# A change to a kernel

A Trainium2 kernel in raw Bass. Each change is traced through the code before it is run; then its result is given, and at the end why.

## The inputs

From the reference program:

~~~python
kernel_name = 'mk_audio_tower_d1_tok_audfeat256_r4_84e5c6'
~~~

The reference program's inputs, by name, type and shape:

~~~text
x: float32 [32, 256, 64]
L0_tok_w: float32 [64]
L0_tok_b: float32 [1]
L0_attn_Wq: float32 [64, 64]
L0_attn_bq: float32 [64]
L0_attn_Wk: float32 [64, 64]
L0_attn_bk: float32 [64]
L0_attn_Wv: float32 [64, 64]
L0_attn_bv: float32 [64]
L0_attn_Wo: float32 [64, 64]
L0_attn_bo: float32 [64]
L0_ffn_gamma: float32 [64]
L0_ffn_beta: float32 [64]
L0_ffn_Wr: float32 [64, 8]
L0_ffn_br: float32 [8]
L0_ffn_W1: float32 [8, 64, 128]
L0_ffn_b1: float32 [8, 128]
L0_ffn_W2: float32 [8, 128, 64]
L0_ffn_b2: float32 [8, 64]
~~~

## The kernel

This version passes the check below. Parts that the changes do not touch are left out, as marked.

~~~python
import concourse.bass as bass
from concourse import mybir
from concourse.alu_op_type import AluOpType as ALU
from contextlib import ExitStack
def audio_tower_kernel(
    nc: bass.Bass,
    x: bass.AP,
    tok_w: bass.AP,
    tok_b: bass.AP,
    Wq: bass.AP,
    bq: bass.AP,
    Wk: bass.AP,
# ... lines 13 to 26 left out
):
# ... lines 28 to 31 left out
    B, N, D = x.shape
    S = out.shape[1]
    P = 128
    T = N // P
    R = 2
    Q = S // R
    NE, HID = W1.shape[0], W1.shape[2]
    UB = 4
    UNITS = B // UB
    TU = UB * T
    C = 2 * S
    G = 4
    MB = 3
    VX = D + 2
    SCALE = float(D) ** -0.5
    EPS = 1e-5
    x_rows = x.rearrange("b (p t) d -> p b (t d)", t=T)
    out_rows = out.rearrange("b (p r) d -> p b (r d)", r=R)
    mixd = nc.dram_tensor("mixd", (UNITS, 2 * NE, C), fp32).ap()
    scored = nc.dram_tensor("scored", (UNITS, UB * N), fp32).ap()
# ... lines 52 to 55 left out
    with ctx:
        def sb(name, shape, dt=fp32):
            return ctx.enter_context(nc.sbuf_tensor(name, shape, dt))
        def sem(name):
            return ctx.enter_context(nc.semaphore(name))
        ident = sb("ident", [P, P])
# ... lines 62 to 64 left out
        tie = sb("tie", [P, 3, P])
        row_no = sb("row_no", [P, S])
        neg_half = sb("neg_half", [Q, 2 * G])
        falling = sb("falling", [Q, NE])
        w_bc = sb("w_bc", [P, D])
# ... lines 70 to 98 left out
        X = sb("X", [P, B, T * D])
        xw = [sb(f"xw{i}", [P, TU, D]) for i in range(2)]
        ssum = sb("ssum", [P, TU])
        score = [sb(f"score{i}", [P, TU]) for i in range(3)]
        scoreT = sb("scoreT", [TU, P])
        expneg = sb("expneg", [P, TU])
        one_plus = sb("one_plus", [P, TU])
        gate = [sb(f"gate{i}", [P, TU]) for i in range(2)]
        srow = [sb(f"srow{i}", [P, UB, N]) for i in range(2)]
        ahead = sb("ahead", [P, TU, N], bf16)
        pick = [sb(f"pick{i}", [P, TU, S]) for i in range(2)]
# ... lines 110 to 116 left out
        qT = sb("qT", [P, 2, S])
        kT = sb("kT", [P, 2, S])
        v = [sb(f"v{i}", [Q, 2, R, 2, VX]) for i in range(2)]
        nmax = [sb(f"nmax{i}", [Q, 2 * R]) for i in range(2)]
        E = [sb(f"E{i}", [Q, 2, R, S]) for i in range(2)]
# ... lines 122 to 127 left out
        ET = [sb(f"ET{i}", [Q, 2, R * S]) for i in range(2)]
# ... lines 129 to 153 left out
        PD = [ctx.enter_context(nc.psum_tensor(f"PD{i}", [P, 2, 512], fp32)) for i in range(4)]
        hT_ps = OT_ps = PD[0][:, 0, 0:C]
        scoreT_ps, rdenT_ps = PD[0][0:TU, 0, 0:P], PD[0][0:2 * G, 0, C:C + Q]
        tie_ps = PD[0][:, 1, 0:3 * P]
        rank_ps = [PD[0][:, 1, 3 * P + TU * i:3 * P + TU * (i + 1)] for i in range(2)]
        qk_ps, ET_ps = PD[1][:, :, 0:2 * S], PD[1][0:Q, :, 0:R * S]
        S_ps, v_ps = PD[2][0:Q, :, 0:R * S], PD[2][0:Q, :, 0:2 * R * VX]
        c_ps, var_ps, rstdT_ps = PD[3][:, 0, 0:C], PD[3][0:Q, 0, C:C + 2 * G], PD[3][0:2 * G, 0, C:C + Q]
        c2_ps, var2_ps, rstd2T_ps = PD[3][:, 1, 0:C], PD[3][0:Q, 1, C:C + 2 * G], PD[3][0:2 * G, 1, C:C + Q]
        hid_ps = [PD[2], PD[1]]
        y_ps = [PD[3][:, 0, 0:C], PD[0][:, 0, 0:C]]
        mT_ps = PD[0][0:2 * NE, 1, 0:C]
# ... lines 166 to 171 stand in the diff
        top1_s, pm1_s, pm2_s = (PD[0][0:Q, 1, 320 + 8 * i:328 + 8 * i] for i in range(3))
# ... lines 173 to 185 stand in the diff
        srow_in = [sem(f"srow_in{i}") for i in range(2)]
        hTp_ok, hT_ok = sem("hTp_ok"), sem("hT_ok")
        cp_ok, sq_ok, varp_ok, veps_ok, rstd_ok = sem("cp_ok"), sem("sq_ok"), sem("varp_ok"), sem("veps_ok"), sem("rstd_ok")
        rstdTp_ok, rstdT_ok, rstdd_ok, rb_in, z_ok = sem("rstdTp_ok"), sem("rstdT_ok"), sem("rstdd_ok"), sem("rb_in"), sem("z_ok")
        qkp_ok, vp_ok, q_ok, k_ok, v_ok = sem("qkp_ok"), sem("vp_ok"), sem("q_ok"), sem("k_ok"), sem("v_ok")
        S_ok, max_ok, exp_ok, ETp_ok, ET_ok, OTp_ok, OT_ok = (
            sem("S_ok"), sem("max_ok"), sem("exp_ok"), sem("ETp_ok"), sem("ET_ok"), sem("OTp_ok"), sem("OT_ok"))
        rd_step, rdenTp_ok, rdenT_ok, rdend_ok, rd_in, attn_ok, h1_ok = (
            sem("rd_step"), sem("rdenTp_ok"), sem("rdenT_ok"), sem("rdend_ok"), sem("rd_in"), sem("attn_ok"), sem("h1_ok"))
        c2p_ok, sq2_ok, var2p_ok, veps2_ok, rstd2_ok = sem("c2p_ok"), sem("sq2_ok"), sem("var2p_ok"), sem("veps2_ok"), sem("rstd2_ok")
        rstd2Tp_ok, rstd2T_ok, rstd2d_ok, rb2_in, u_ok = (
            sem("rstd2Tp_ok"), sem("rstd2T_ok"), sem("rstd2d_ok"), sem("rb2_in"), sem("u_ok"))
        lgp_ok, top, tanh_ok, mTp_ok, mT_ok, mixd_ok = (
            sem("lgp_ok"), sem("top"), sem("tanh_ok"), sem("mTp_ok"), sem("mT_ok"), sem("mixd_ok"))
        mb_in = [[sem(f"mb_in{i}_{h}") for h in range(2)] for i in range(MB)]
        TOP = 17
        hidp_ok, hid_ok, yp_ok, ye_ok, acc_ok = sem("hidp_ok"), sem("hid_ok"), sem("yp_ok"), sem("ye_ok"), sem("acc_ok")
        backp_ok, y_ok = sem("backp_ok"), sem("y_ok")
        stored = [sem(f"stored{i}") for i in range(4)]
        rb0_ok = sem("rb0_ok")
        last_ok, last_y_ok = [sem(f"last_ok{i}") for i in range(2)], sem("last_y_ok")
# ... lines 207 to 210 left out
        def tile(u):
            return slice(u * UB, (u + 1) * UB)
        def cols(pr, qt=0, n=1):
            c0 = pr * S + qt * Q
            return slice(c0, c0 + n * Q)
# ... lines 216 to 221 stand in the diff
                queue.wait_ge(ye_ok, NE * (n - MB + 1))
            e0, e1 = half * NE // 2, (half + 1) * NE // 2
            for i, p in enumerate(halves):
                queue.dma_start(mb[n % MB][p, e0:e1, :].rearrange("p e c -> p (e c)"),
                                mixd[n, i * NE + e0:i * NE + e1, :].rearrange("e c -> (e c)").partition_broadcast(D))\
# ... lines 227 to 235 stand in the diff
                sp.dma_start(bk_col[p, :], bk.unsqueeze(1)).then_inc(attn_in, 16)
            sp.dma_start(bv_col[:, :], bv.unsqueeze(1)).then_inc(attn_in, 16)
# ... lines 238 to 248 stand in the diff
            def spread(dst, line, done):
                for i, p in enumerate(halves):
                    sp.dma_start(dst[p, :], line[i * G:(i + 1) * G, :].rearrange("g q -> (g q)").partition_broadcast(D))\
                        .then_inc(done, 16)
            def write_std(u):
                sp.wait_ge(rstdT_ok, u)
                sp.dma_start(rstdd[u], rstdT[:, :]).then_inc(rstdd_ok, 16)
            def read_std(u):
                sp.wait_ge(rstdd_ok, 16 * u)
                sp.wait_ge(z_ok, u)
                spread(rbc, rstdd[u], rb_in)
            def write_den(u):
                sp.wait_ge(rdenT_ok, u + 1)
                sp.dma_start(rdend[u], rdenT[:, :]).then_inc(rdend_ok, 16)
            def read_den(u):
                sp.wait_ge(rdend_ok, 16 * (u + 1))
                if u >= 1:
                    sp.wait_ge(attn_ok, u)
                spread(rdbc, rdend[u], rd_in)
            def write_std2(u):
                sp.wait_ge(rstd2T_ok, u + 1)
                sp.dma_start(rstd2d[u], rstd2T[:, :]).then_inc(rstd2d_ok, 16)
            def read_std2(u):
                sp.wait_ge(rstd2d_ok, 16 * (u + 1))
                if u >= 1:
                    sp.wait_ge(u_ok, u)
                spread(rbc2, rstd2d[u], rb2_in)
            def write_mix(n):
                sp.wait_ge(mT_ok, n + 1)
                sp.dma_start(mixd[n], mT[:, :]).then_inc(mixd_ok, 16)
            def store(n):
                sp.wait_ge(y_ok, n + 1)
                sp.dma_start(out_rows[:, tile(n), :],
# ... lines 282 to 290 stand in the diff
                sp.dma_start(b2_nat[:, p], b2).then_inc(ffn_in, 16)
            write_scores(2)
            read_scores(2)
            for s in range(UNITS):
                if (u := unit(s, 4)) is not None:
                    write_std2(u)
                    read_std2(u)
                if s >= 1 and (u := unit(s, -2)) is not None:
                    write_scores(u)
                    read_scores(u)
# ... lines 301 to 335 left out
            for pr, done in enumerate((y_ok, last_y_ok)):
                sp.wait_ge(done, UNITS if pr == 0 else 1)
                b0 = (UNITS - 1) * UB + 2 * pr
                sp.dma_start(out_rows[:, b0:b0 + 2, :],
                             y[3][:, pr, :, :, :].rearrange("q p r d -> q p (r d)")).then_inc(stored[3], 16)
            for i in range(4):
                sp.wait_ge(stored[i], 16 * (UNITS // 4 + (i == 3)))
        @block.gpsimd
        def _(pool):
            pool.wait_ge(dve_prep, 1)
            pool.affine_select(out=tie[:, 0, :], in_=tie[:, 0, :], compare_op=ALU.is_gt, fill=0.0, base=1,
                               pattern=[[-1, P]], channel_multiplier=1).then_inc(pool_prep, 1)
            pool.affine_select(out=tie[:, 1:3, :], in_=tie[:, 1:3, :], compare_op=ALU.is_gt, fill=0.0, base=0,
                               pattern=[[0, 2], [-1, P]], channel_multiplier=1).then_inc(pool_prep, 1)
            pool.iota(row_no[:, :], pattern=[[1, R], [R, Q]], base=0, channel_multiplier=0,
                      allow_small_or_imprecise_dtypes=True).then_inc(pool_prep, 1)
            pool.affine_select(out=ident[:, :], in_=ident[:, :], compare_op=ALU.not_equal, fill=1.0,
# ... lines 353 to 355 left out
            pool.wait_ge(wbc_in, 16)
            def weigh(u):
                pool.wait_ge(x_in[u], 16)
                if u >= 2:
                    pool.wait_ge(sc_ok, 2 * (u - 2) + 1)
                pool.tensor_tensor(xw[u % 2][:, :, :], X[:, tile(u), :].rearrange("p b (t d) -> p (b t) d", d=D),
# ... lines 362 to 368 stand in the diff
                pool.wait_ge(veps_ok, u + 1)
                if u >= 1:
                    pool.wait_ge(rstdTp_ok, u)
                pool.tensor_tensor(rstd[:, :], veps[:, :], neg_half[:, :], ALU.pow).then_inc(rstd_ok, 1)
            def inverse_std2(u):
# ... lines 374 to 377 left out
            def scale_out(u):
# ... lines 379 to 382 left out
                pool.tensor_tensor(attn[:, :], OT[:, :], rdbc[:, :], ALU.mult).then_inc(attn_ok, 1)
            def gather(k):
                n, e = divmod(k, NE)
                pool.wait_ge(ye_ok, k + 1)
                if e == 0:
                    pool.wait_ge(h1_ok, n + 1)
                    if n >= 4:
                        pool.wait_ge(backp_ok, n - 3)
                else:
# ... lines 392 to 402 stand in the diff
                    apply_gate(u)
# ... lines 404 to 409 stand in the diff
                    inverse_std2(u)
            scale_out(UNITS - 3)
            inverse_std2(UNITS - 3)
            scale_out(UNITS - 2)
            for k in range(K - 4):
# ... lines 415 to 421 left out
            for i in range(4):
                pool.wait_ge(ye_ok, K - 3 + i)
                if i == 0:
                    pool.wait_ge(acc_ok, K - 4)
                else:
                    pool.wait_ge(last_ok[1], i)
                pool.tensor_tensor(acc[3][:, S:C], acc[3][:, S:C], ye[i][:, S:C], ALU.add).then_inc(last_ok[1], 1)
# ... lines 429 to 438 stand in the diff
                act.activation(woT[:, :], woT_ps, ACT.Copy).then_inc(act_prep, 1)
                for i, p in enumerate(halves):
                    act.activation(wq_bd[p, p], wqT_ps[p, :], ACT.Copy)
                    act.activation(wk_bd[p, p], wkT_ps[p, :], ACT.Copy)
                    act.activation(wv_bd[p, i, D:D + 1], wqT_ps[p, 0:1], ACT.Copy)
                    act.activation(wv_bd[p, i, D + 1:VX], wkT_ps[p, 0:1], ACT.Copy)
                act.wait_ge(pe_prep, 2)
                for i, p in enumerate(halves):
                    act.activation(wv_bd[p, i, 0:D], wv_ps[p, :], ACT.Copy)
                act.activation(vbias[:, 0:D], bv_ps, ACT.Copy).then_inc(act_prep, 1)
                act.activation(bq_col[:, :], bq_raw[:, :], ACT.Copy, scale=SCALE).then_inc(act_prep, 1)
            def prepare_ffn():
                act.wait_ge(w1_in, 16 * N_W1)
                act.wait_ge(late_in, 16 * N_LATE)
                act.activation(w1_g[:, :, :], w1_raw[:, :, :], ACT.Identity, scale=gamma_col[:, 0:1]).then_inc(act_prep, 1)
            def exp_neg(u):
                act.wait_ge(sc_ok, 2 * u + 2)
                if u >= 1:
# ... lines 457 to 466 stand in the diff
                    act.wait_ge(rstdd_ok, 16 * (u - 1))
                act.activation(rstdT[:, :], rstdT_ps, ACT.Copy).then_inc(rstdT_ok, 1)
            def copy_denT(u):
                act.wait_ge(rdenTp_ok, u + 1)
                if u >= 1:
                    act.wait_ge(rdend_ok, 16 * u)
                act.activation(rdenT[:, :], rdenT_ps, ACT.Copy).then_inc(rdenT_ok, 1)
            def copy_std2T(u):
# ... lines 475 to 477 left out
                act.activation(rstd2T[:, :], rstd2T_ps, ACT.Copy).then_inc(rstd2T_ok, 1)
            def copy_hT(u):
                act.wait_ge(hTp_ok, u + 1)
                act.activation(H[:, u, :], hT_ps, ACT.Copy).then_inc(hT_ok, 1)
# ... lines 482 to 486 left out
            def copy_q(u):
# ... lines 488 to 490 left out
                act.activation(qT[:, :, :], qk_ps[:, :, 0:S], ACT.Identity, bias=bq_col[:, 0:1], scale=SCALE).then_inc(q_ok, 1)
            def copy_k(u):
                act.activation(kT[:, :, :], qk_ps[:, :, S:2 * S], ACT.Identity, bias=bk_col[:, 0:1]).then_inc(k_ok, 1)
            def softmax(u, pr):
# ... lines 495 to 498 left out
                for p in range(2):
                    act.wait_ge(max_ok, 4 * u + 2 * pr + p + 1)
                    for qt in range(R):
                        last = act.activation(E[pr][:, p, qt, :], S_ps[:, p, qt * S:(qt + 1) * S], ACT.Exp,
                                              bias=nmax[pr][:, p * R + qt:p * R + qt + 1], scale=1.0,
                                              accum_out=den[u % 2][:, p, pr, qt:qt + 1])
                last.then_inc(exp_ok, 1)
            def copy_ET(u, pr):
# ... lines 507 to 509 left out
                act.activation(ET[pr][:, :, :], ET_ps, ACT.Copy).then_inc(ET_ok, 1)
            def copy_OT(u):
# ... lines 512 to 514 left out
                act.activation(OT[:, :], OT_ps, ACT.Copy).then_inc(OT_ok, 1)
# ... lines 516 to 523 left out
            def copy_mT(n):
# ... lines 525 to 527 left out
                act.activation(mT[:, :], mT_ps, ACT.Copy, scale=0.5).then_inc(mT_ok, 1)
# ... lines 529 to 535 left out
            def copy_y(n):
# ... lines 537 to 539 left out
                for pr in range(2):
                    last = act.activation(y[n % 4][:, pr, :, :, :].rearrange("q p r d -> q r p d"),
                                          back_ps.rearrange("q (a r p d) -> q a r p d", a=2, r=R, p=2)[:, pr],
                                          ACT.Copy)
                last.then_inc(y_ok, 1)
            def copy_last_y():
                act.wait_ge(backp_ok, UNITS)
                act.wait_ge(stored[3], 16 * (UNITS // 4 - 1))
# ... lines 548 to 562 stand in the diff
            act.dma_start(br_bc[:, :], br.partition_broadcast(Q)).then_inc(late_in, 16)
            act.dma_start(w2_sb[:, :, :], W2.rearrange("e h d -> h e d")).then_inc(w2_in, 16)
            for s in range(UNITS):
                if (u := unit(s, 2)) is not None:
                    copy_ET(u, 0)
# ... lines 568 to 570 left out
                if s == 1:
                    act.wait_ge(rstdTp_ok, 1)
                    act.activation(rbc[:, :], rstd0_ps, ACT.Copy).then_inc(rb0_ok, 1)
                if (u := unit(s, -4)) is not None:
                    load_x(act, u)
# ... lines 576 to 578 left out
                if s >= 1 and (u := unit(s, -2)) is not None:
                    copy_scoreT(u)
# ... lines 581 to 591 left out
                if s == 1:
                    prepare_ffn()
                if s >= 1 and (u := unit(s, -2)) is not None:
                    exp_neg(u)
# ... lines 596 to 610 left out
            for half in range(2):
                read_mix(act, 0, half)
# ... lines 613 to 645 left out
        def _(pe):
            def prepare_attn():
                pe.wait_ge(attn_in, 16 * N_ATTN)
                pe.transpose(wqT_ps, wq_nat[:, :, :].rearrange("o c d -> o (c d)"), ident[0:D, 0:D])
                pe.transpose(wkT_ps, wk_nat[:, :, :].rearrange("o c d -> o (c d)"), ident[0:D, 0:D])
                pe.transpose(woT_ps, wo_nat[:, :], ident[0:D, 0:D]).then_inc(pe_prep, 1)
                pe.wait_ge(act_prep, 1)
                pe.matmul(wv_ps, wv_nat[:, :, :].rearrange("o c d -> o (c d)"), woT[:, :], start=True, stop=True)
                pe.matmul(bv_ps, bv_col[:, 0:1].to_broadcast([D, Q]), woT[:, :], start=True, stop=True)\
                    .then_inc(pe_prep, 1)
            def expert_bias(e0, e1):
                pe.wait_ge(ffn_in, 16 * N_FFN)
                pe.wait_ge(w1_in, 16 * N_W1)
                for e in range(e0, e1):
                    pe.matmul(w1b_ps[:, e:e + 1], w1_raw[0:D, e, :], beta_col[:, :], start=True, stop=True)
            def prepare_ffn():
# ... lines 662 to 680 stand in the diff
                    for p in range(2):
                        b = 2 * pr + p
                        last = pe.matmul(hT_ps[halves[p], cols(pr, 0, R)], X[:, u * UB + b, t * D:(t + 1) * D],
                                         pick[u % 2][:, b * T + t, :], start=(t == 0), stop=(t == T - 1))
                if pr == 1:
                    last.then_inc(hTp_ok, 1)
# ... lines 687 to 691 left out
            def variance(u):
                pe.wait_ge(sq_ok, u + 1)
                for g in range(G):
                    last = pe.matmul(var_ps.rearrange("q (p g) -> q p g", g=G)[:, :, g], sq[:, g * Q:(g + 1) * Q], ones2[:, :],
                                     start=True, stop=True)
                last.then_inc(varp_ok, 1)
            def turn_std(u):
                pe.wait_ge(rstd_ok, u + 1)
                pe.transpose(rstdT_ps, rstd[:, :], ident[0:Q, 0:Q]).then_inc(rstdTp_ok, 1)
            def spread_std0():
                pe.wait_ge(rstd_ok, 1)
                for p in range(2):
                    for g in range(G):
                        last = pe.matmul(rstd0_ps[halves[p], g * Q:(g + 1) * Q],
                                         rstd[:, p * G + g:p * G + g + 1].to_broadcast([Q, D]), ident[0:Q, 0:Q],
                                         start=True, stop=True)
                last.then_inc(rstdTp_ok, 1)
            def turn_den(u):
                pe.wait_ge(rd_step, 3 * (u + 1))
                pe.transpose(rdenT_ps, rden_qk[:, :], ident[0:Q, 0:Q]).then_inc(rdenTp_ok, 1)
            def turn_std2(u):
                pe.wait_ge(rstd2_ok, u + 1)
                pe.transpose(rstd2T_ps, rstd2[:, :], ident[0:Q, 0:Q]).then_inc(rstd2Tp_ok, 1)
            def project(u):
                pe.wait_ge(z_ok, u + 1)
                if u >= 1:
                    pe.wait_ge(ET_ok, 2 * u)
                for i, w in enumerate((wq_bd, wk_bd)):
                    for pr in range(2):
                        for p in range(2):
                            last = pe.matmul(qk_ps[halves[p ^ pr], pr, i * S:(i + 1) * S], w[halves[p], halves[p]],
# ... lines 723 to 729 stand in the diff
                        last = pe.matmul(v_ps[:, pr, qt * 2 * VX:(qt + 1) * 2 * VX], zT[u % 2][:, cols(pr, qt)],
                                         wv_bd[:, :, :].rearrange("p a c -> p (a c)"), start=True, stop=True)
                last.then_inc(vp_ok, 1)
            def scores(u, pr):
                if pr == 0:
# ... lines 735 to 738 left out
                for qt in range(R):
                    for p in range(2):
                        if pr == 0 and qt == 0:
                            pe.wait_ge(v_ok, 2 * u + p + 1)
                        last = pe.matmul(S_ps[:, p, qt * S:(qt + 1) * S], qT[halves[p ^ pr], pr, qt * Q:(qt + 1) * Q],
                                         kT[halves[p ^ pr], pr, :], start=True, stop=True)
                last.then_inc(S_ok, 1)
            def turn_exp(u, pr):
# ... lines 747 to 750 left out
                for p in range(2):
                    for kt in range(R):
                        for qt in range(R):
                            last = pe.transpose(ET_ps[:, p, kt * S + qt * Q:kt * S + (qt + 1) * Q],
                                                E[pr][:, p, qt, kt * Q:(kt + 1) * Q], ident[0:Q, 0:Q])
                last.then_inc(ETp_ok, 1)
            def attend(u, pr):
                pe.wait_ge(ET_ok, 2 * u + pr + 1)
# ... lines 759 to 765 stand in the diff
                                         ET[pr][:, p, kt * S:(kt + 1) * S], start=(kt == 0), stop=(kt == R - 1))
                last.then_inc(OTp_ok, 1)
            def centre2(u):
                pe.wait_ge(h1_ok, u + 1)
                if u >= 1:
                    pe.wait_ge(u_ok, u)
                pe.matmul(c2_ps, center[:, :], H[:, u, :], start=True, stop=True).then_inc(c2p_ok, 1)
            def variance2(u):
                pe.wait_ge(sq2_ok, u + 1)
                for g in range(G):
                    last = pe.matmul(var2_ps.rearrange("q (p g) -> q p g", g=G)[:, :, g], sq2[:, g * Q:(g + 1) * Q], ones2[:, :],
                                     start=True, stop=True)
                last.then_inc(var2p_ok, 1)
            def logits(n):
                pe.wait_ge(u_ok, n + 1)
                if n == 0:
                    pe.wait_ge(dve_prep, 8)
                else:
                    pe.wait_ge(mT_ok, n)
                for g in range(G):
                    last = pe.matmul(lg_ps[:, 2 * g:2 * g + 2, :], uT[:, n, g * Q:(g + 1) * Q],
                                     wr_bd[:, :, :].rearrange("p a e -> p (a e)"), start=True, stop=True)
                last.then_inc(lgp_ok, 1)
            def turn_mix(n):
                pe.wait_ge(top, TOP * (n + 1))
                for g in range(G):
                    last = pe.transpose(mT_ps[:, g * Q:(g + 1) * Q],
                                        mix[:, 2 * g:2 * g + 2, :].rearrange("q a e -> q (a e)"), ident[0:Q, 0:Q])
                last.then_inc(mTp_ok, 1)
            def hidden(k):
# ... lines 796 to 806 left out
                for p in range(2):
                    last = pe.matmul(hid_ps[k % 2][:, p, 0:C], w1_g[halves[p], e, :], uT[halves[p], n, :],
                                     start=True, stop=True)
                last.then_inc(hidp_ok, 1)
            def second(k):
# ... lines 812 to 819 left out
                for p in range(2):
                    last = pe.matmul(y_ps[k % 2][halves[p], :], w2_sb[:, e, :], hid[k % 4][:, p, :], start=True, stop=True)
                last.then_inc(yp_ok, 1)
            def turn_back(n):
                pe.wait_ge(acc_ok, NE * (n + 1))
                if n == 0:
                    pe.wait_ge(u_ok, UNITS)
                else:
                    pe.wait_ge(y_ok, n)
                for g in range(G):
# ... lines 830 to 839 stand in the diff
                select(s, 0)
                select(s, 1)
                if (u := unit(s, 4)) is not None:
                    turn_std2(u)
                if s == 1:
                    spread_std0()
# ... lines 846 to 864 stand in the diff
                    attend(u, 0)
                    attend(u, 1)
                    turn_den(u)
                if (u := unit(s, 3)) is not None:
                    centre2(u)
                if s >= 1:
                    turn_std(s)
                if (u := unit(s, 1)) is not None:
# ... lines 873 to 878 stand in the diff
            turn_exp(UNITS - 2, 1)
            turn_std2(UNITS - 4)
            project(UNITS - 1)
            values(UNITS - 1)
            attend(UNITS - 2, 0)
# ... lines 884 to 929 left out
            for pr in range(2):
                pe.wait_ge(last_ok[pr], 4)
                for r in range(R):
                    last = pe.transpose(last_ps[pr][:, r * P:(r + 1) * P], acc[3][:, cols(pr, r)], ident[:, :])
                last.then_inc(backp_ok, 1)
        @block.vector
        def _(dve):
            dve.memset(tie[:, :, :], -2e-38)
            dve.memset(ident[:, :], 0.0).then_inc(dve_prep, 1)
            dve.memset(block_mean[:, :], 0.0)
            dve.memset(ones2[:, :], 0.0)
            dve.memset(wq_bd[:, :], 0.0)
            dve.memset(wk_bd[:, :], 0.0)
# ... lines 943 to 956 stand in the diff
            def gate_value(u):
                dve.wait_ge(expneg_ok, u + 1)
                dve.tensor_scalar(one_plus[:, :], expneg[:, :], 1.0, None, ALU.add).then_inc(gate_ok, 1)
                dve.wait_ge(gate_ok, 2 * u + 1)
# ... lines 961 to 981 stand in the diff
                    dve.wait_ge(rstd_ok, u)
                dve.tensor_scalar(veps[:, :], var_ps, EPS, None, ALU.add).then_inc(veps_ok, 1)
            def normalise(u):
                if u == 0:
# ... lines 986 to 991 left out
                dve.tensor_tensor(zT[u % 2][:, :], c_ps, rbc[:, :], ALU.mult).then_inc(z_ok, 1)
            def copy_v(u):
# ... lines 994 to 997 left out
                for pr in range(2):
                    dve.tensor_tensor(v[u % 2][:, pr, :, :, :].rearrange("q r p c -> q (r p) c"),
                                      v_ps[:, pr, :].rearrange("q (g c) -> q g c", c=VX),
                                      vbias[:, None, :].to_broadcast([Q, 2 * R, VX]), ALU.add).then_inc(v_ok, 1)
            def row_max(u, pr):
# ... lines 1003 to 1005 left out
                for p in range(2):
                    dve.tensor_reduce(nmax[pr][:, p * R:(p + 1) * R], S_ps[:, p, :].rearrange("q (r s) -> q r s", r=R),
                                      AX.X, ALU.max, negate=True).then_inc(max_ok, 1)
            def one_over_den(u):
# ... lines 1010 to 1015 left out
                dve.scalar_tensor_tensor(out=by_p[1], in0=vu[:, :, :, D], scalar=0.0, in1=by_p[0],
                                         op0=ALU.not_equal, op1=ALU.mult).then_inc(rd_step, 1)
# ... lines 1018 to 1020 left out
                dve.scalar_tensor_tensor(out=by_p[2], in0=vu[:, :, :, D + 1], scalar=0.0, in1=by_p[1],
                                         op0=ALU.not_equal, op1=ALU.mult).then_inc(rd_step, 1)
# ... lines 1023 to 1031 left out
            def normalise2(u):
                dve.wait_ge(rb2_in, 32 * (u + 1))
                dve.tensor_tensor(uT[:, u, :], c2_ps, rbc2[:, :], ALU.mult).then_inc(u_ok, 1)
            def prepare_router():
                dve.wait_ge(ffn_in, 16 * N_FFN)
                dve.wait_ge(late_in, 16 * N_LATE)
                for i, p in enumerate(halves):
                    dve.tensor_scalar(wr_bd[p, i, :], wr_raw[p, :], gamma_col[p, 0:1], None, ALU.mult)
            def prepare_ffn():
                dve.wait_ge(pe_prep, 3)
                dve.wait_ge(late_in, 16 * N_LATE)
                dve.tensor_copy(b1_T[:, :], b1_ps).then_inc(dve_prep, 1)
                dve.tensor_copy(b2_col[:, :], b2_ps)
                dve.wait_ge(dve_prep, 6)
                dve.tensor_tensor(br_eff[:, :], wrb_ps, br_bc[:, :], ALU.add)
                dve.tensor_tensor(b1_eff[:, :], w1b_ps, b1_T[:, :], ALU.add).then_inc(dve_prep, 1)
# ... lines 1048 to 1051 left out
            def bc(a):
                return a[:, :, None].to_broadcast([Q, 2 * G, NE])
            def route(n, part):
                done = TOP * n
                if part == 0:
                    dve.wait_ge(lgp_ok, n + 1)
                    dve.tensor_tensor(lg[:, :, :], lg_ps, br_eff[:, None, :].to_broadcast([Q, 2 * G, NE]), ALU.add)\
                        .then_inc(top, 1)
                    dve.wait_ge(top, done + 1)
                    dve.tensor_reduce(top1_s, lg[:, :, :], AX.X, ALU.max).then_inc(top, 1)
                    dve.wait_ge(top, done + 2)
                    dve.tensor_tensor(is1[:, :, :], lg[:, :, :], bc(top1_s), ALU.is_equal).then_inc(top, 1)
                    dve.wait_ge(top, done + 3)
                    dve.tensor_tensor(pr1[:, :, :], is1[:, :, :], fall_s[:, None, :].to_broadcast([Q, 2 * G, NE]), ALU.mult)\
                        .then_inc(top, 1)
                if part == 1:
                    dve.wait_ge(top, done + 4)
                    dve.tensor_reduce(pm1_s, pr1[:, :, :], AX.X, ALU.max).then_inc(top, 1)
                    dve.wait_ge(top, done + 5)
                    dve.tensor_tensor(sel1_s, pr1[:, :, :], bc(pm1_s), ALU.is_equal).then_inc(top, 1)
                    dve.wait_ge(top, done + 6)
                    dve.scalar_tensor_tensor(out=lg2_s, in0=sel1_s, scalar=-3e38, in1=lg[:, :, :],
                                             op0=ALU.mult, op1=ALU.add).then_inc(top, 1)
                    dve.wait_ge(top, done + 7)
                    dve.tensor_reduce(top2[:, :], lg2_s, AX.X, ALU.max).then_inc(top, 1)
                if part == 2:
                    dve.wait_ge(top, done + 8)
                    dve.tensor_tensor(is2[:, :, :], lg2_s, bc(top2[:, :]), ALU.is_equal).then_inc(top, 1)
                    dve.tensor_tensor(gap[:, :], top1_s, top2[:, :], ALU.subtract).then_inc(top, 1)
                    dve.wait_ge(top, done + 9)
                    dve.tensor_tensor(pr2[:, :, :], is2[:, :, :], fall_s[:, None, :].to_broadcast([Q, 2 * G, NE]), ALU.mult)\
                        .then_inc(top, 1)
                    dve.wait_ge(top, done + 11)
                    dve.tensor_reduce(pm2_s, pr2[:, :, :], AX.X, ALU.max).then_inc(top, 1)
                    dve.wait_ge(top, done + 12)
                    dve.tensor_tensor(sel2[:, :, :], pr2[:, :, :], bc(pm2_s), ALU.is_equal).then_inc(top, 1)
                if part == 3:
                    dve.wait_ge(top, done + 13)
                    dve.tensor_tensor(both_s, sel1_s, sel2[:, :, :], ALU.add).then_inc(top, 1)
                    dve.tensor_tensor(diff_s, sel1_s, sel2[:, :, :], ALU.subtract).then_inc(top, 1)
                    dve.wait_ge(top, done + 15)
                    dve.wait_ge(tanh_ok, n + 1)
                    dve.tensor_tensor(lean[:, :, :], diff_s, bc(tanh[:, :]), ALU.mult).then_inc(top, 1)
# ... lines 1095 to 1098 left out
            def weighted(k):
# ... lines 1100 to 1105 left out
                dve.scalar_tensor_tensor(out=ye[k % 4][:, :], in0=y_ps[k % 2], scalar=b2_col[:, e:e + 1],
                                         in1=mb[n % MB][:, e, :], op0=ALU.add, op1=ALU.mult).then_inc(ye_ok, 1)
            dve.wait_ge(pool_prep, 2)
            dve.tensor_copy(tie_ps, tie[:, :, :].rearrange("p a b -> p (a b)")).then_inc(dve_prep, 1)
            dve.wait_ge(dve_prep, 2)
            dve.memset(block_mean[halves[0], halves[0]], 1.0 / D)
            dve.memset(block_mean[halves[1], halves[1]], 1.0 / D)
            dve.memset(ones2[halves[0], 0:1], 1.0)
            dve.memset(ones2[halves[1], 1:2], 1.0).then_inc(dve_prep, 1)
            dve.wait_ge(pool_prep, 4)
# ... lines 1116 to 1139 stand in the diff
                if (u := unit(s, 2)) is not None:
                    one_over_den(u)
                normalise(s - 1)
                if (u := unit(s, -1)) is not None:
                    compare(u, 1)
                if (u := unit(s, 3)) is not None:
                    residual(u)
                copy_v(s - 1)
                var_eps(s)
                row_max(s - 1, 0)
                if (u := unit(s, 4)) is not None:
                    normalise2(u)
# ... lines 1152 to 1158 stand in the diff
                if (u := unit(s, 3)) is not None:
                    var_eps2(u)
                if (u := unit(s, -3)) is not None:
                    score_sum(u)
                if (u := unit(s, -2)) is not None:
# ... lines 1164 to 1183 left out
            for k in range(K):
# ... lines 1185 to 1200 left out
                if k >= K - 4:
# ... lines 1202 to 1207 left out
                    dve.tensor_tensor(acc[3][:, 0:S], acc[3][:, 0:S], ye[i][:, 0:S], ALU.add).then_inc(last_ok[0], 1)
# ... lines 1209 to 1232 left out
~~~

## The check

Each version is built for the chip and then run in the instruction-level simulator with its race detector on. The run must end, and the outputs must be finite and agree with the reference within bounds. A version can fail by a data race, a semaphore race, a deadlock, NaN or inf, wrong values, a read of memory that it has not written, or a refusal by the build. The simulator fills memory that was never written with NaN and refuses most reads of bytes that still belong to an earlier tile.

## Change 1, to the kernel above

~~~diff
--- before.py
+++ after.py
@@ -166,6 +166,8 @@
         back_ps = PD[3][0:Q, 1, :]
         last_ps = [PD[3][0:Q, 1, 0:2 * P], PD[2][0:Q, 0, 0:2 * P]]
         rstd0_ps = PD[1][:, 0, 0:C]
+        line0_ps = PD[1][:, :, :]
+        early_scoreT_ps = PD[2][0:TU, 0, 0:P]
         def scratch(i):
             return PD[0][0:Q, 1, i * 64:(i + 1) * 64].rearrange("p (g e) -> p g e", e=NE)
         lg_ps, sel1_s, lg2_s, both_s, diff_s = (scratch(i) for i in range(5))
@@ -173,13 +175,14 @@
         fall_s = PD[0][0:Q, 1, C:C + NE]
         wqT_ps, wkT_ps, woT_ps = PD[3][:, 0, 0:D], PD[3][:, 0, D:2 * D], PD[3][0:D, 0, 2 * D:3 * D]
         wv_ps, bv_ps = PD[3][:, 1, 0:D], PD[3][0:Q, 1, D:2 * D]
-        w1b_ps, b1_ps, b2_ps, wrb_ps = (PD[2][:, 0, NE * i:NE * (i + 1)] for i in range(4))
+        w1b_ps, b1_ps, b2_ps, wrb_ps = (PD[0][:, 1, 416 + NE * i:416 + NE * (i + 1)] for i in range(4))
         wrb_ps = wrb_ps[0:Q]
         x_in = [sem(f"x_in{i}") for i in range(UNITS)]
         wbc_in, bcol_in, w2_in = sem("wbc_in"), sem("bcol_in"), sem("w2_in")
         attn_in, ffn_in, w1_in, late_in = sem("attn_in"), sem("ffn_in"), sem("w1_in"), sem("late_in")
         N_ATTN, N_FFN, N_W1, N_LATE = 11, 6, 2, 5
         pool_prep, pe_prep, act_prep, dve_prep = sem("pool_prep"), sem("pe_prep"), sem("act_prep"), sem("dve_prep")
+        xw0_ok, line0_ok = sem("xw0_ok"), sem("line0_ok")
         xw_ok, sc_ok, scoreTp_ok, scoreT_ok, scored_ok = (
             sem("xw_ok"), sem("sc_ok"), sem("scoreTp_ok"), sem("scoreT_ok"), sem("scored_ok"))
         expneg_ok, gate_ok, xg_ok, cmp_ok, pick_ok = sem("expneg_ok"), sem("gate_ok"), sem("xg_ok"), sem("cmp_ok"), sem("pick_ok")
@@ -216,6 +219,9 @@
         halves = [slice(p * D, (p + 1) * D) for p in range(2)]
         def load_x(queue, u):
             queue.dma_start(X[:, tile(u), :], x_rows[:, tile(u), :]).then_inc(x_in[u], 16)
+        def load_x0(queue, half):
+            bs = slice(half * UB // 2, (half + 1) * UB // 2)
+            queue.dma_start(X[:, bs, :], x_rows[:, bs, :]).then_inc(x_in[0], 16)
         def read_mix(queue, n, half):
             queue.wait_ge(mixd_ok, 16 * (n + 1))
             if n >= MB:
@@ -227,9 +233,9 @@
                     .then_inc(mb_in[n % MB][half], 16)
         @block.sync
         def _(sp):
-            load_x(sp, 0)
+            load_x0(sp, 0)
             sp.dma_start(b_col[:, :], tok_b.partition_broadcast(P)).then_inc(bcol_in, 16)
-            load_x(sp, 2)
+            load_x(sp, 1)
             sp.dma_start(wo_nat[:, :], Wo).then_inc(attn_in, 16)
             for p in halves:
                 sp.dma_start(bq_raw[p, :], bq.unsqueeze(1)).then_inc(attn_in, 16)
@@ -238,11 +244,11 @@
             sp.dma_start(vbias[:, D:D + 1], bq[0:1].partition_broadcast(Q)).then_inc(attn_in, 16)
             sp.dma_start(vbias[:, D + 1:VX], bk[0:1].partition_broadcast(Q)).then_inc(attn_in, 16)
             def write_scores(u):
-                sp.wait_ge(scoreT_ok, u + 1)
+                sp.wait_ge(scoreT_ok, u)
                 sp.dma_start(scored[u].rearrange("(g p) -> g p", p=P), scoreT[:, :]).then_inc(scored_ok, 16)
             def read_scores(u):
-                sp.wait_ge(scored_ok, 16 * (u + 1))
-                if u >= 2:
+                sp.wait_ge(scored_ok, 16 * u)
+                if u >= 3:
                     sp.wait_ge(cmp_ok, TU * (u - 1))
                 sp.dma_start(srow[u % 2][:, :, :].rearrange("p b n -> p (b n)"), scored[u].partition_broadcast(P))\
                     .then_inc(srow_in[u % 2], 16)
@@ -282,9 +288,7 @@
                              y[n % 4][:, :, :, :, :].rearrange("q a p r d -> q (a p) (r d)")).then_inc(stored[n % 4], 16)
             sp.dma_start(beta_col[:, :], beta.unsqueeze(1)).then_inc(ffn_in, 16)
             sp.dma_start(b1_nat[:, :], b1).then_inc(ffn_in, 16)
-            write_scores(0)
             write_scores(1)
-            read_scores(0)
             read_scores(1)
             for p in halves:
                 sp.dma_start(wr_raw[p, :], Wr).then_inc(ffn_in, 16)
@@ -362,7 +366,8 @@
                                    w_bc[:, None, :].to_broadcast([P, TU, D]), ALU.mult).then_inc(xw_ok, 1)
             def apply_gate(u):
                 pool.wait_ge(gate_ok, 2 * (u + 1))
-                pool.wait_ge(xw_ok, u + 1)
+                if u >= 1:
+                    pool.wait_ge(xw_ok, u)
                 x_u = X[:, tile(u), :].rearrange("p b (t d) -> p (b t) d", d=D)
                 pool.tensor_tensor(x_u, x_u, gate[u % 2][:, :, None].to_broadcast([P, TU, D]), ALU.mult).then_inc(xg_ok, 1)
             def inverse_std(u):
@@ -392,11 +397,9 @@
                     pool.wait_ge(acc_ok, k)
                 pool.tensor_tensor(acc[n % 4][:, :], H[:, n, :] if e == 0 else acc[n % 4][:, :], ye[k % 4][:, :], ALU.add)\
                     .then_inc(acc_ok, 1)
-            weigh(0)
             weigh(1)
             weigh(2)
             apply_gate(0)
-            weigh(3)
             pool.wait_ge(dve_prep, 2)
             for s in range(UNITS):
                 if (u := unit(s, -1)) is not None:
@@ -404,6 +407,8 @@
                 if (u := unit(s, 3)) is not None:
                     scale_out(u)
                 inverse_std(s)
+                if s == 0:
+                    weigh(3)
                 if (u := unit(s, -4)) is not None:
                     weigh(u)
                 if (u := unit(s, 3)) is not None:
@@ -429,10 +434,11 @@
         @block.scalar
         def _(act):
             act.dma_start(w_bc[:, :], tok_w.partition_broadcast(P)).then_inc(wbc_in, 16)
-            load_x(act, 1)
+            load_x0(act, 1)
             act.dma_start(wq_nat[:, :, :], Wq.unsqueeze(1).to_broadcast([D, 2, D])).then_inc(attn_in, 16)
             act.dma_start(wk_nat[:, :, :], Wk.unsqueeze(1).to_broadcast([D, 2, D])).then_inc(attn_in, 16)
             act.dma_start(wv_nat[:, :, :], Wv.unsqueeze(1).to_broadcast([D, 2, D])).then_inc(attn_in, 16)
+            load_x(act, 2)
             def prepare_attn():
                 act.wait_ge(pe_prep, 1)
                 act.wait_ge(dve_prep, 2)
@@ -457,10 +463,10 @@
                     act.wait_ge(gate_ok, 2 * u)
                 act.activation(expneg[:, :], score[u % 3][:, :], ACT.Exp, scale=-1.0).then_inc(expneg_ok, 1)
             def copy_scoreT(u):
-                act.wait_ge(scoreTp_ok, u + 1)
-                if u >= 1:
-                    act.wait_ge(scored_ok, 16 * u)
-                act.activation(scoreT[:, :], scoreT_ps, ACT.Copy).then_inc(scoreT_ok, 1)
+                act.wait_ge(scoreTp_ok, u)
+                if u >= 2:
+                    act.wait_ge(scored_ok, 16 * (u - 1))
+                act.activation(scoreT[:, :], scoreT_ps if u >= 3 else early_scoreT_ps, ACT.Copy).then_inc(scoreT_ok, 1)
             def copy_stdT(u):
                 act.wait_ge(rstdTp_ok, u + 1)
                 if u >= 2:
@@ -548,15 +554,14 @@
                 act.activation(y[3][:, 0, :, :, :].rearrange("q p r d -> q r p d"),
                                last_ps[0].rearrange("q (r p d) -> q r p d", r=R, p=2), ACT.Copy).then_inc(y_ok, 1)
             exp_neg(0)
-            copy_scoreT(0)
+            copy_scoreT(1)
             exp_neg(1)
-            copy_scoreT(1)
             prepare_attn()
+            load_x(act, 3)
+            copy_scoreT(2)
+            exp_neg(2)
             for p in halves:
                 act.dma_start(w1_raw[p, :, :], W1.rearrange("e d h -> d e h")).then_inc(w1_in, 16)
-            copy_scoreT(2)
-            exp_neg(2)
-            load_x(act, 3)
             for p in halves:
                 act.dma_start(gamma_col[p, :], gamma.unsqueeze(1)).then_inc(late_in, 16)
                 act.dma_start(bo_col[p, :], bo.unsqueeze(1)).then_inc(late_in, 16)
@@ -662,19 +667,27 @@
                 pe.matmul(wrb_ps, beta_col[:, 0:1].to_broadcast([D, Q]), wr_raw[0:D, :], start=True, stop=True)
                 pe.transpose(b1_ps, b1_nat[:, :], ident[0:NE, 0:NE])
                 pe.transpose(b2_ps, b2_nat[:, :], ident[0:NE, 0:NE]).then_inc(pe_prep, 1)
+            def spread_score0():
+                pe.wait_ge(sc_ok, 2)
+                for g in range(TU):
+                    last = pe.transpose(line0_ps[:, g // 4, (g % 4) * P:(g % 4 + 1) * P],
+                                        score[0][:, g:g + 1].to_broadcast([P, P]), ident[:, :])
+                    if g % 4 == 3:
+                        last.then_inc(line0_ok, 1)
             def turn_score(u):
                 pe.wait_ge(sc_ok, 2 * u + 2)
-                if u >= 1:
-                    pe.wait_ge(scoreT_ok, u)
+                if u >= 2:
+                    pe.wait_ge(scoreT_ok, u - 1)
                 if u >= 3:
                     pe.wait_ge(hT_ok, u - 1)
                 if u >= 5:
                     pe.wait_ge(OT_ok, u - 4)
-                pe.transpose(scoreT_ps, score[u % 3][:, :], ident[:, :]).then_inc(scoreTp_ok, 1)
+                pe.transpose(scoreT_ps if u >= 3 else early_scoreT_ps, score[u % 3][:, :], ident[:, :]).then_inc(scoreTp_ok, 1)
             def select(u, pr):
-                pe.wait_ge(pick_ok, u + 1)
+                pe.wait_ge(pick_ok, 2 * u + pr + 1)
                 pe.wait_ge(xg_ok, u + 1)
-                pe.wait_ge(scoreT_ok, min(max(u + 2, 3), UNITS))
+                if u >= 2:
+                    pe.wait_ge(scoreT_ok, min(u + 1, UNITS - 1))
                 if u >= 3:
                     pe.wait_ge(OT_ok, u - 2)
                 for t in range(T):
@@ -723,7 +736,9 @@
                                              zT[u % 2][halves[p], cols(pr, 0, R)], start=True, stop=True)
                 last.then_inc(qkp_ok, 1)
             def values(u):
-                if u >= 1:
+                if u == 0:
+                    pe.wait_ge(scoreT_ok, 2)
+                else:
                     pe.wait_ge(exp_ok, 2 * u)
                 for pr in range(2):
                     for qt in range(R):
@@ -759,7 +774,7 @@
                 pe.wait_ge(v_ok, 2 * (u + 1))
                 if pr == 0:
                     pe.wait_ge(hT_ok, min(u + 3, UNITS))
-                    pe.wait_ge(scoreT_ok, min(u + 5, UNITS))
+                    pe.wait_ge(scoreT_ok, min(u + 4, UNITS - 1))
                 for kt in range(R):
                     for p in range(2):
                         last = pe.matmul(OT_ps[halves[p], cols(pr, 0, R)], v[u % 2][:, pr, kt, p, 0:D],
@@ -830,10 +845,9 @@
                     last = pe.transpose(back_ps[:, g * P:(g + 1) * P], acc[n % 4][:, g * Q:(g + 1) * Q], ident[:, :])
                 last.then_inc(backp_ok, 1)
             pe.wait_ge(pool_prep, 4)
-            turn_score(0)
+            spread_score0()
             turn_score(1)
             prepare_attn()
-            turn_score(2)
             pe.wait_ge(dve_prep, 5)
             pe.wait_ge(act_prep, 3)
             for s in range(UNITS):
@@ -846,19 +860,14 @@
                 if (u := unit(s, 2)) is not None:
                     turn_exp(u, 1)
                 if s == 0:
-                    expert_bias(0, 2)
+                    turn_score(2)
                 centre(s)
-                if s == 0:
-                    expert_bias(2, 4)
                 if s >= 1 and (u := unit(s, -2)) is not None:
                     turn_score(u)
                 if (u := unit(s, 1)) is not None:
                     project(u)
                     values(u)
                 variance(s)
-                if s == 0:
-                    expert_bias(4, NE)
-                    prepare_ffn()
                 if (u := unit(s, 1)) is not None:
                     scores(u, 0)
                 if (u := unit(s, 2)) is not None:
@@ -873,6 +882,9 @@
                     scores(u, 1)
                 if (u := unit(s, 3)) is not None:
                     variance2(u)
+                if s == 1:
+                    expert_bias(0, NE)
+                    prepare_ffn()
                 if (u := unit(s, 1)) is not None:
                     turn_exp(u, 0)
             logits(0)
@@ -943,14 +955,22 @@
             dve.memset(wv_bd[:, :, :], 0.0)
             dve.memset(wr_bd[:, :, :], 0.0)
             dve.memset(neg_half[:, :], -0.5).then_inc(dve_prep, 1)
+            def weigh0():
+                dve.wait_ge(x_in[0], 32)
+                dve.wait_ge(wbc_in, 16)
+                dve.tensor_tensor(xw[0][:, :, :], X[:, tile(0), :].rearrange("p b (t d) -> p (b t) d", d=D),
+                                  w_bc[:, None, :].to_broadcast([P, TU, D]), ALU.mult).then_inc(xw0_ok, 1)
             def score_sum(u):
-                dve.wait_ge(xw_ok, u + 1)
-                if u >= 1:
+                if u == 0:
+                    dve.wait_ge(xw0_ok, 1)
+                else:
+                    dve.wait_ge(xw_ok, u)
                     dve.wait_ge(sc_ok, 2 * u)
                 dve.tensor_reduce(ssum[:, :], xw[u % 2][:, :, :], AX.X, ALU.add).then_inc(sc_ok, 1)
                 dve.wait_ge(sc_ok, 2 * u + 1)
                 if u >= 3:
-                    dve.wait_ge(scoreTp_ok, u - 2)
+                    if u >= 4:
+                        dve.wait_ge(scoreTp_ok, u - 3)
                     dve.wait_ge(expneg_ok, u - 2)
                     dve.wait_ge(cmp_ok, TU * (u - 2))
                 dve.tensor_scalar(score[u % 3][:, :], ssum[:, :], b_col[:, 0:1], None, ALU.add).then_inc(sc_ok, 1)
@@ -961,21 +981,29 @@
                 if u >= 2:
                     dve.wait_ge(xg_ok, u - 1)
                 dve.reciprocal(gate[u % 2][:, :], one_plus[:, :]).then_inc(gate_ok, 1)
+            tie_sb = tie[:, :, :].rearrange("p a b -> p (a b)")
             def compare(u, pr):
-                dve.wait_ge(srow_in[u % 2], 16 * (u // 2 + 1))
-                if u >= 1:
+                if u == 0:
+                    dve.wait_ge(line0_ok, pr + 1)
+                else:
+                    dve.wait_ge(srow_in[u % 2], 16 * ((u + 1) // 2))
                     dve.wait_ge(cmp_ok, TU * u)
                 for g in range(4 * pr, 4 * pr + 4):
                     b, t = divmod(g, T)
-                    dve.scalar_tensor_tensor(out=ahead[:, g, :], in0=srow[u % 2][:, b, :], scalar=score[u % 3][:, g:g + 1],
-                                             in1=tie_ps[:, (1 - t) * P:(1 - t) * P + N], op0=ALU.subtract, op1=ALU.is_gt,
+                    line, order = srow[u % 2][:, b, :], tie_ps
+                    if u == 0:
+                        line, order = line0_ps[:, b // 2, b % 2 * N:(b % 2 + 1) * N], tie_sb
+                    dve.scalar_tensor_tensor(out=ahead[:, g, :], in0=line, scalar=score[u % 3][:, g:g + 1],
+                                             in1=order[:, (1 - t) * P:(1 - t) * P + N], op0=ALU.subtract, op1=ALU.is_gt,
                                              accum_out=rank_ps[u % 2][:, g:g + 1]).then_inc(cmp_ok, 1)
-            def one_hot(u):
-                dve.wait_ge(cmp_ok, TU * (u + 1))
+            def one_hot(u, prs=(0, 1)):
+                dve.wait_ge(cmp_ok, TU * u + 4 * (prs[-1] + 1))
                 if u >= 2:
                     dve.wait_ge(hTp_ok, u - 1)
-                dve.tensor_tensor(pick[u % 2][:, :, :], row_no[:, None, :].to_broadcast([P, TU, S]),
-                                  rank_ps[u % 2][:, :, None].to_broadcast([P, TU, S]), ALU.is_equal).then_inc(pick_ok, 1)
+                gs, n = slice(4 * prs[0], 4 * (prs[-1] + 1)), 4 * len(prs)
+                dve.tensor_tensor(pick[u % 2][:, gs, :], row_no[:, None, :].to_broadcast([P, n, S]),
+                                  rank_ps[u % 2][:, gs, None].to_broadcast([P, n, S]), ALU.is_equal)\
+                    .then_inc(pick_ok, len(prs))
             def var_eps(u):
                 dve.wait_ge(varp_ok, u + 1)
                 if u >= 1:
@@ -1116,24 +1144,25 @@
             dve.wait_ge(dve_prep, 4)
             dve.tensor_tensor(center[:, :], ident[:, :], block_mean[:, :], ALU.subtract).then_inc(dve_prep, 1)
             dve.wait_ge(bcol_in, 16)
+            weigh0()
             score_sum(0)
             score_sum(1)
             gate_value(0)
+            for pr in range(2):
+                compare(0, pr)
+                one_hot(0, [pr])
             score_sum(2)
             gate_value(1)
-            compare(0, 0)
-            compare(0, 1)
-            one_hot(0)
-            compare(1, 0)
-            compare(1, 1)
-            one_hot(1)
+            for pr in range(2):
+                compare(1, pr)
+                one_hot(1, [pr])
             var_eps(0)
-            score_sum(3)
             gate_value(2)
             compare(2, 0)
-            prepare_ffn()
+            score_sum(3)
             for s in range(1, UNITS):
                 if s == 2:
+                    prepare_ffn()
                     prepare_router()
                 if s >= 2 and (u := unit(s, -1)) is not None:
                     compare(u, 0)
@@ -1152,7 +1181,7 @@
                 if (u := unit(s, -1)) is not None:
                     one_hot(u)
                 if s == UNITS - 2:
-                    dve.wait_ge(pick_ok, UNITS)
+                    dve.wait_ge(pick_ok, 2 * UNITS)
                     dve.tensor_copy(fall_s, falling[:, :]).then_inc(dve_prep, 1)
                     dve.wait_ge(dve_prep, 8)
                 row_max(s - 1, 1)
~~~

### Trace

1. The hunks, in order.
- Names: `line0_ps` is all of PD[1]; `early_scoreT_ps` is PD[2] bank 0.
- `w1b_ps` and its three neighbours move from PD[2] bank 0 to PD[0] bank 1, columns 416 on. New semaphores `xw0_ok`, `line0_ok`.
- Unit 0 of X loads in two halves, both raising `x_in[0]`. SP takes unit 1, ACT units 2 and 3.
- SP: score lines start at unit 1; thresholds drop by one unit.
- Pool: `weigh(0)` goes; `xw_ok` counts from unit 1; `weigh(3)` moves behind `inverse_std(0)`.
- ACT: `copy_scoreT` starts at 1 and uses the early region for 1 and 2.
- PE: `spread_score0`; new counts in `turn_score`, `select`, `values`, `attend`; `turn_score(2)` moves to s=0, the expert biases to s=1.
- DVE: `weigh0`, a split `one_hot`, `compare(0)` from PSUM, `score_sum(3)` later, `prepare_ffn` at s=2, final `pick_ok` wait doubled.

2. Shapes. `range(4 * pr, 4 * pr + 4)` with TU = 8 gives T = 2, N = 256. The 64-column scratch gives NE = 8. The wait on every pick before `fall_s` is written fits C = 384 (S = 192, Q = 96), where `fall_s` lies on `rank_ps[0]`. Bank 1 of PD[0] then holds tie 0..383, ranks 384..399, biases 416..447. No bytes overlap.

3. Unit 0 load. Does 32 prove both halves? Each DMA gives 16 and `weigh0` waits 32, the full total, so a mixed partial count cannot satisfy it. `apply_gate(0)` overwrites X after `gate_ok` 2, and DVE reaches that after `xw0_ok` 1. `w_bc` is waited with `wbc_in` 16. Closed.

4. xw slots. `weigh(1)` raises `xw_ok` to 1 and `score_sum(1)` waits 1. `weigh(2)` writes xw[0] after `sc_ok` 1, the end of reduction 0. `weigh(3)` waits `sc_ok` 3. At s=0 `weigh(3)` precedes `weigh(4)`, so the count follows the unit.

5. `line0_ps` content. The transpose gives out[i,j] = score[j,g] at bank g//4, column (g%4)*128. Batch b reads bank b//2, columns (b%2)*256 on, which is t*128+p, the same order as `"(g p) -> g p"` with unit offset. g=3 raises `line0_ok` to 1 and g=7 to 2; the Trainium skill says matmuls complete in program order, so each increment covers its bank. DVE may read bank 0 while PE writes bank 1, because those are different banks.

6. Operands of `compare(0)`. The Trainium skill's PSUM page allows VectorE one tensor input from PSUM. Here in0 is PSUM and `tie_sb` is SBUF, so the swap is needed and legal. `tie` is complete: DVE waited `pool_prep` 2. Its slice ends at 384. Values equal `tie_ps`, a copy of it.

7. Reuse of PD[1]. `spread_std0` waits `rstd_ok` 1, which comes through `veps_ok` 1, issued by DVE after `one_hot(0,[1])` had waited `cmp_ok` 8. `project(0)` waits `z_ok` 1, later still. Closed.

8. Score turning. `turn_score(1)` raises `scoreTp_ok` to 1; ACT copies to `scoreT_ok` 1. `turn_score(2)` waits `scoreT_ok` 1 before rewriting the early region. `values(0)`, the next PD[2] writer, waits `scoreT_ok` 2. `turn_score(3)` uses PD[0] bank 0 and waits `hT_ok` 2. `select(2)` waits 3, with `turn_score(3)` issued at s=1. `attend(u)` runs at s=u+2 and waits u+4, with `turn_score(u+4)` earlier in that trip. The cap UNITS-1 is the total. Closed.

9. Lines in SBUF. srow[1] serves units 1, 3: waits 16, 32. srow[0] serves units 2, 4: (2+1)//2 = 1 gives 16, then 32. `read_scores(3)` waits `cmp_ok` 16, the end of `compare(1)`. `copy_scoreT(2)` waits `scored_ok` 16 before rewriting `scoreT`.

10. score slots. `score_sum(3)` rewrites score[0]. PE's reads ended at `line0_ok` 2, which DVE waited; ACT's by `expneg_ok` 1; comparisons by `cmp_ok` 8. `score_sum(4)` waits `scoreTp_ok` 1, which is `turn_score(1)`. Closed.

11. Is there a cycle at start? DVE reaches `var_eps(0)` after both picks. PE s=0 needs `pick_ok` 2 and `xg_ok` 1, then `sc_ok` 6, which `score_sum(2)` gives before `var_eps(0)`. ACT's `exp_neg(2)` needs `gate_ok` 4, from `gate_value(1)`, also before it. SP writes line 2 after `scoreT_ok` 2. `compare(2,0)` then gets its line. `score_sum(3)` needs `weigh(3)`, behind `inverse_std(0)`, which needs only `veps_ok` 1. DVE's `prepare_ffn` at s=2 waits `pe_prep` 3 from PE at s=1, which needs DVE's s=1 work only. No cycle.

12. Picks. `one_hot(0,[0])` waits `cmp_ok` 4 and `one_hot(0,[1])` waits 8. Later calls wait 8(u+1) and add 2. `select(u,pr)` waits 2u+pr+1, and 2*UNITS is the final sum. Is an increment of 2 legal? The Trainium skill's quick reference says compute semaphores increment by 1. It names no build check for another amount, so this stays a modest risk.

13. Biases in PD[0] bank 1. PE writes there at s=1 after `scores(0,1)`. `compare(2,1)` precedes `copy_v(0)`, and PE waited `v_ok` for `scores(0,0)`, so comparisons up to unit 2 are ordered. `compare(3,0)` comes after DVE's `prepare_ffn` with its `pe_prep` 3 wait. The exception is `one_hot(2)`: it reads `rank_ps[0]` in this bank, after `row_max(0,0)`. The start of `scores` for pr=1 is left out; nothing printed puts `one_hot(2)` before PE's write. The Trainium skill's PSUM page says disjoint columns in one bank and quadrant still collide.

14. How close is it? `one_hot(2)` streams 8*192 = 1536 elements, about 1.6 us. If the second scores depend on the first exponentials, as S_ps reuse requires, PE first sits through the rest of ACT's four exponentials and then four fp32 matmuls of 192 columns. The bias matmuls probably begin after the read ends. A detector comparing bytes finds columns 384..391 and 416..447 disjoint; one comparing banks by ordering alone would object.

15. Bias values. `expert_bias(0, NE)` keeps its `ffn_in` and `w1_in` waits. DVE reads the results after `pe_prep` 3, before any route scratch. A cleared written-bit in this bank harms nothing, as no matmul accumulates there. `dve_prep` 6 to 8 keep their order.

16. Weighing. Counts, slots and values close. The open points are the bank shared by the bias matmuls with `one_hot(2)`, possible rather than certain, and the increment of 2. The riskiest new access is `compare(0)` on `line0_ps`, closed by `dve.wait_ge(line0_ok, pr + 1)`. The forecast is a pass, with a bank conflict as the likeliest failure.

Verdict before the run: it passes the check (chance of passing: 68 in 100).

### Result

The version failed with a data race.

~~~text
PsumBankConflict: PSUM bank conflict (core 0): PE WRITE(PD0) and the earlier DVE READ(PD0) both use PSUM bank 1, partitions 0-31, and nothing orders them: the earlier instruction is DVE instruction #66 and engine PE is only synchronized with DVE instructions through #65.
Prior Instruction I-2914 : DVE TensorTensor out=[dt.float32@pick0_set:[[1632, 128], [1, 1632]]] in=[dt.float32@row_no_set:[[204, 128], [0, 8], [1, 204]], dt.float32@PD0_set+896:[[1024, 128], [1, 8], [0, 204]]] op=AluOpType.is_equal  update:S[pick_ok]+=2
Current Instruction I-1448 :  PE Matmult wait:S[w1_in]>=32 out=[dt.float32@PD0_set+928:[[1024, 128], [1, 1]]] in=[dt.float32@beta_col_set:[[1, 64], [1, 1]], dt.float32@w1_raw_set:[[1024, 64], [1, 128]]] start_tensor_calc=True stop_tensor_calc=True tile_size=(64, 128) tile_position=(0, 0) 
~~~

## Trying a fix

Step 13 found this: DVE #66 is `one_hot(2)`, reading `rank_ps[0]` at PD0+896; PE's first bias matmul writes PD0+928, bank 1, synchronized only through #65. PE needs that read's completion, `pick_ok` 6, before `expert_bias`; waiting there keeps the new bias region.

~~~diff
--- before.py
+++ after.py
@@ -884,4 +884,5 @@
                     variance2(u)
                 if s == 1:
+                    pe.wait_ge(pick_ok, 2 * (s + 2))
                     expert_bias(0, NE)
                     prepare_ffn()
~~~

At s=1 the wait is for 6, the total after `one_hot(2)`. DVE's next use of the bank is in `prepare_ffn`, behind `pe_prep` 3. `one_hot(2)` needs `cmp_ok` 24 and `hTp_ok` 1, and nothing printed before it needs the biases, so no cycle appears. The next increment of `pick_ok` comes after the biases. The remaining risk is a later fault in left-out lines that this one hid, which is modest beside the closed order. Chance of passing: 84 in 100.

The patched version passed the check.

The run confirms that `pick_ok` 6 before `expert_bias(0, NE)` closes the reported pair and brings no deadlock in the simulator; the patched version was not run on a chip. The patch cures the fault: PE really waits for the read to complete. It gives up any overlap of `one_hot(2)` with the bias matmuls and the PE work queued behind them. The bias region and the move to s = 1 stay. The printed code shows no second place to mend, and no hunk was tested alone.

## Why change 1 failed

The rule is on the Trainium skill's PSUM page: two engines may not use one bank and 32-partition quadrant at once, even at disjoint columns. The check applies it as an ordering test.

Before the change the biases lay in PD[2] bank 0, so PE's bias matmuls did not touch the bank of the ranks, and no wait on a pick was needed.

The bytes are disjoint, but a chip would be harmed whenever the accesses overlap in time: the page reports `PSUM_COLLISION` and mostly wrong reads. Whether they overlap here was not run.

The trace in hindsight. Step 13 reached the exact pair and the rule. Step 14 then set it aside with "The bias matmuls probably begin after the read ends", an estimate of duration where an ordering was required. The check includes a race detector, and the step itself noted that "one comparing banks by ordering alone would object". The printed s = 1 order, `row_max(0, 0)`, `one_hot(2)`, `row_max(0, 1)`, gives no increment from the pick that PE awaits before `expert_bias`; the patched version adds that wait.

Step 2's S, Q and C are false; its T, N and NE stand. The message shows S = 204, so Q = 102 and C = 408. `fall_s` is at columns 408 to 415, beside the ranks and not on them; `dve.wait_ge(pick_ok, 2 * UNITS)` does not prove a byte overlap. Step 14's 1536 elements should be 1632, about 1.7 us at one per cycle, and its matmuls have 204 columns.

Step 12's "Later calls wait 8(u+1) and add 2" is false for unit 1: `one_hot(1, [pr])` is split too, waits `cmp_ok` 12 and then 16, and adds 1 each time; the totals still hold. Step 12's doubt is settled for the build and simulator only: the message prints `S[pick_ok]+=2`, and the patched version passed with that increment.

To carry over. When a change moves matmul outputs into another PSUM bank or to a later trip, list every other engine's access to that bank and quadrant and find a semaphore that orders each against the write. Disjoint columns or an estimate of durations do not replace that wait.
